# A change to a kernel

A Trainium2 kernel in raw Bass. Each change is traced through the code before it is run; then its result is given, and at the end why.

## The kernel

This version passes the check below. Parts that the changes do not touch are left out, as marked.

~~~python
from contextlib import ExitStack
import concourse.bass as bass
from concourse import mybir
F32 = mybir.dt.float32
I32 = mybir.dt.int32
BF16 = mybir.dt.bfloat16
ALU = mybir.AluOpType
ACT = mybir.ActivationFunctionType
AX = mybir.AxisListType
RMAX = bass.bass_isa.ReduceOp.max
P = 128
D = 64
GT = 4
BT = 8
BE = BT * P
W = 64
SLOTS = 4
# ... lines 18 to 22 left out
class Shapes:
    def __init__(self, n_nodes, n_edges, r0, r1):
        self.N, self.E, self.R0, self.R1 = n_nodes, n_edges, r0, r1
        self.NG = -(-n_nodes // (GT * P))
        self.NT = self.NG * GT
        self.NPAD = self.NT * P
        self.NWIN = max(self.NPAD, n_nodes + W)
        self.NREAL = -(-n_edges // BE)
        self.OVERLAP = self.NREAL * BE - n_edges
        self.ROUNDS = -(-self.NREAL // SLOTS)
        self.NB = self.ROUNDS * SLOTS
class Item:
    def __init__(self, i, k, slots, done, used):
        self.i, self.k, self.slots, self.done, self.used = i, k, slots, done, used
        self.slot, self.bank = k % slots, k % 2
        self.number = i * slots + k
    def exists(self, among=None):
        n = self.number
        return not isinstance(n, int) or (n >= 0 and (among is None or n < among))
    def first_use(self):
        return isinstance(self.number, int) and self.number < self.slots
    def count(self):
        return self.done + (self.k + 1)
    def slot_count(self, each):
        return (self.used + (self.k // self.slots + 1)) * each
    def back(self, lag):
        return Item(self.i, self.k - lag, self.slots, self.done, self.used)
def each_block(eng, sh, passes, step, drain=0, peeled=1, at_end=None):
    with eng.Fori(0, passes) as j:
        for i in range(peeled):
            done, used = eng.snap(j * sh.NB + i * SLOTS), eng.snap(j * sh.ROUNDS + i)
            for k in range(SLOTS):
                step(Item(i, k, SLOTS, done, used))
        with eng.Fori(peeled, sh.ROUNDS - 1) as i:
            done, used = eng.snap(j * sh.NB + i * SLOTS), eng.snap(j * sh.ROUNDS + i)
            for k in range(SLOTS):
                step(Item(i, k, SLOTS, done, used))
        done = eng.snap(j * sh.NB + (sh.NB - SLOTS))
        used = eng.snap(j * sh.ROUNDS + (sh.ROUNDS - 1))
        for k in range(SLOTS + drain):
# ... lines 63 to 82 stand in the diff
        @block.gpsimd
        def _(pool):
            nc.gpsimd.memset(m.ident[:, :], 0.0).then_inc(s_zero, 1)
            pool.wait_ge(s_zero, 1)
            nc.gpsimd.affine_select(out=m.ident[:, :], in_=m.ident[:, :], compare_op=ALU.not_equal, fill=1.0,
                                    base=0, pattern=[[-1, P]], channel_multiplier=1).then_inc(s_const, 1)
            nc.gpsimd.iota(m.iota[:, :], pattern=[[1, W]], base=0, channel_multiplier=0,
                           allow_small_or_imprecise_dtypes=True).then_inc(s_const, 1)
            nc.gpsimd.iota(m.lane[:, :], pattern=[[0, 1]], base=0, channel_multiplier=1,
                           allow_small_or_imprecise_dtypes=True).then_inc(s_const, 1)
# ... lines 93 to 99 stand in the diff
    loads_of = [4 * ((r > 0) + (n - r)) * 16 for n, r in zip(rows_of, real_of)]
    loaded = [sem(f"idx_loaded{q}") for q in range(2)]
    indexed, masked, turned = sem("idx_made"), sem("idx_masked"), sem("idx_turned")
    taken = [sem("idx_taken_v"), sem("idx_taken_s")]
    stored = [sem(f"idx_stored{q}") for q in range(2)]
    bounds, spans_ready = sem("idx_bounds"), sem("idx_spans")
# ... lines 106 to 258 stand in the diff
    eng.dma_start(dst[0:sh.N - whole * P, whole, :], dram[whole * P:sh.N, :]).then_inc(loaded, 16)
def layernorm_relu(nc, sem, sh, name, h, x, scratch, x_dram=None, h_dram=None):
    cleared, loaded, made, root, kept = (sem(f"{name}_{x}") for x in ("cleared", "loaded", "made", "root", "kept"))
    with ExitStack() as local:
        def sb(what):
            return local.enter_context(nc.sbuf_tensor(f"{name}_{what}", [P, sh.NT], F32))
        mean, var, std, rstd = sb("mean"), sb("var"), sb("std"), sb("rstd")
        wide = [P, sh.NT, D]
        with nc.Block() as block:
            @block.sync
            def _(sp):
                if x_dram is not None:
                    sp.wait_ge(cleared, 1)
                    load_nodes(sp, sh, x, x_dram, loaded)
                if h_dram is not None:
                    sp.wait_ge(made, 7)
                    sp.dma_start(h_dram.rearrange("(t p) d -> p t d", p=P), h[:, :, :]).then_inc(kept, 16)
                    sp.wait_ge(kept, 16)
            @block.vector
            def _(dve):
                v = nc.vector
                if x_dram is not None:
                    v.memset(x[:, sh.N // P:sh.NT, :], 0.0).then_inc(cleared, 1)
                    dve.wait_ge(loaded, 32)
                v.tensor_reduce(mean[:, :], x[:, :, :], AX.X, ALU.add).then_inc(made, 1)
                dve.wait_ge(made, 1)
                v.scalar_tensor_tensor(h[:, :, :], mean[:, :].unsqueeze(2).to_broadcast(wide), -1.0 / D, x[:, :, :],
                                       ALU.mult, ALU.add).then_inc(made, 1)
                dve.wait_ge(made, 2)
                v.tensor_tensor(scratch[:, :, :], h[:, :, :], h[:, :, :], ALU.mult).then_inc(made, 1)
                dve.wait_ge(made, 3)
                v.tensor_reduce(var[:, :], scratch[:, :, :], AX.X, ALU.add).then_inc(made, 1)
                dve.wait_ge(made, 4)
                v.tensor_scalar(std[:, :], var[:, :], 1.0 / D, LN_EPS, ALU.mult, ALU.add).then_inc(made, 1)
                dve.wait_ge(root, 1)
                v.reciprocal(rstd[:, :], std[:, :]).then_inc(made, 1)
                dve.wait_ge(made, 6)
                v.scalar_tensor_tensor(h[:, :, :], h[:, :, :], 0.0, rstd[:, :].unsqueeze(2).to_broadcast(wide),
                                       ALU.max, ALU.mult).then_inc(made, 1)
                dve.wait_ge(made, 7)
            @block.scalar
# ... lines 300 to 306 stand in the diff
    banks = n_rel // per_bank
    w_in, staged, turned, ht_ready, projected, rooted = (sem(f"{name}_{x}") for x in (
# ... lines 309 to 314 stand in the diff
            return local.enter_context(nc.sbuf_tensor(f"{name}_{what}", shape, F32))
        def psum(what, lanes, n):
            return [local.enter_context(nc.psum_tensor(f"{name}_{what}{q}", [lanes, 512], F32)) for q in range(n)]
        w = sb("w", [D, n_rel, D])
        w_root, b_root = sb("w_root", [D, D]), sb("b_root", [D, 1])
        h_tile = sb("h_tile", [P, 2, GT, D])
        ht = sb("ht", [D, 2, GT * P])
        rows = sb("rows", [P, 2, GT, n_rel, wide])
        ps_t = psum("ps_t", D, 2)
        ps_w = [psum(f"ps_w{u}", P, banks) for u in range(2)]
        ps_r = psum("ps_r", D, 2) if root is not None else None
        def columns(g):
            return bass.ds(g.number * (GT * P), GT * P)
        with nc.Block() as block:
            @block.sync
            def _(sp):
                sp.dma_start(w[:, :, :], weights.rearrange("r i o -> i r o")).then_inc(w_in, 16)
                if root is not None:
                    sp.dma_start(w_root[:, :], root).then_inc(w_in, 16)
                    sp.dma_start(b_root[:, :], bias.rearrange("(o a) -> o a", a=1)).then_inc(w_in, 16)
                def step(g):
                    sp.wait_ge(rows_ready, g.count() * GT)
                    if with_h:
                        sp.wait_ge(copies_ready, g.count())
# ... lines 339 to 352 stand in the diff
                def turn(g):
                    if g.back(2).exists():
                        pe.wait_ge(ht_ready, g.back(2).count())
                    pe.wait_ge(staged, g.count())
                    hold(pe, m)
                    for u in range(GT):
                        last = nc.tensor.transpose(ps_t[g.slot][:, u * P:(u + 1) * P], h_tile[:, g.slot, u, :],
                                                   m.ident[:, :])
                    last.then_inc(turned, 1)
                def project(g):
                    pe.wait_ge(ht_ready, g.count())
                    if root is not None:
                        if g.back(2).exists():
# ... lines 366 to 369 left out
                    for u in range(GT):
                        if u >= 2 or g.back(1).exists():
                            pe.wait_ge(rows_ready, (g.done + g.k) * GT + (u - 1))
                        for b in range(banks):
                            last = nc.tensor.matmul(
                                ps_w[u % 2][b][:, 0:per_bank * D], ht[:, g.slot, u * P:(u + 1) * P],
                                w[:, b * per_bank:(b + 1) * per_bank, :].rearrange("i r o -> i (r o)"),
                                start=True, stop=True)
                        last.then_inc(projected, 1)
                def step(g):
                    if h is not None and g.exists(sh.NG):
# ... lines 381 to 387 stand in the diff
                    act.wait_ge(w_in, n_w)
                def copy_turned(g):
                    if g.back(2).exists():
                        act.wait_ge(projected, g.back(2).count() * GT)
                    if h is not None:
                        act.wait_ge(turned, g.count())
                        nc.scalar.copy(ht[:, g.slot, :], ps_t[g.slot][:, :]).then_inc(ht_ready, 1)
# ... lines 395 to 398 left out
                def copy_h(g):
                    if g.back(2).exists():
                        act.wait_ge(stored[g.slot], g.back(2).slot_count(16))
                    hold(act, m)
                    nc.scalar.copy(rows[:, g.slot, :, :, 0:D],
                                   h[:, bass.ds(g.number * GT, GT), :].unsqueeze(2).to_broadcast(
                                       [P, GT, n_rel, D])).then_inc(copies_ready, 1)
                def start_sums(g):
                    act.wait_ge(rooted, g.count())
                    hold(act, m)
                    nc.scalar.activation(m.sums[0:D, columns(g)], ps_r[g.slot][:, :], ACT.Identity,
                                         bias=b_root[:, :]).then_inc(sums_ready, 1)
                def step(g):
                    if g.exists(sh.NG):
                        copy_turned(g)
                        if with_h:
# ... lines 415 to 421 stand in the diff
                    if g.back(2).exists():
                        dve.wait_ge(stored[g.slot], g.back(2).slot_count(16))
                    for u in range(GT):
                        dve.wait_ge(projected, (g.done + g.k) * GT + (u + 1))
                        for b in range(banks):
                            last = nc.vector.tensor_copy(
# ... lines 428 to 434 stand in the diff
    if t.back(2).exists():
        pool.wait_ge(used, t.back(2).count())
        hold(pool, m)
    nc.gpsimd.tensor_copy(slots[:, t.slot, :, :], source).then_inc(staged, 1)
def passes_of(eng, m):
    span = eng.value_load(m.span_i[0:1, 0:1], min_val=0, max_val=m.max_span)
    return eng.snap(span // W + 1)
def near_or_far(eng, m, program):
    place = eng.value_load(m.span_i[0:1, 1:2], min_val=0, max_val=m.max_place)
    with eng.If(place < P):
        program(True)
    with eng.Else():
        program(False)
def next_windows(nc, dve, sh, m, moved, j):
    nc.vector.tensor_scalar(m.base_f[:, :], m.base_f[:, :], float(W), float(sh.N), ALU.add, ALU.min
                            ).then_inc(moved, 1)
    nc.vector.tensor_scalar(m.base_i[:, :], m.base_i[:, :], W, sh.N, ALU.add, ALU.min).then_inc(moved, 1)
    dve.wait_ge(moved, (j + 1) * 2)
def first_windows(nc, sem, m, name):
    spread = sem(f"{name}_windows")
    with nc.Block() as block:
        @block.sync
        def _(sp):
            sp.dma_start(m.base_f[:, :], m.base_f_dram.rearrange("b a -> (b a)").partition_broadcast(P)
                         ).then_inc(spread, 16)
            sp.dma_start(m.base_i[:, :], m.base_i_dram.rearrange("b a -> a b")).then_inc(spread, 16)
            sp.wait_ge(spread, 32)
def attention_edges(nc, sem, sh, m, table, edge_attr):
    loaded = [sem(f"att_loaded{q}") for q in range(SLOTS)]
# ... lines 464 to 473 left out
    with ExitStack() as local:
        def sb(name, shape, dt=F32):
            return local.enter_context(nc.sbuf_tensor(name, shape, dt))
        def psum(name):
            return [local.enter_context(nc.psum_tensor(f"{name}{q}", [P, 512], F32)) for q in range(2)]
# ... lines 479 to 481 left out
        near = sb("att_near", [P, SLOTS, BT, D])
# ... lines 483 to 493 left out
        ps_turn, ps_spread = (local.enter_context(nc.psum_tensor(n, [P, 512], F32)) for n in ("ps_turn", "ps_spread"))
        ps_place = local.enter_context(nc.psum_tensor("ps_place", [P, BE], F32))
# ... lines 496 to 627 left out
                    def step(b):
                        for stage, lag in stages:
                            if b.back(lag).exists(sh.NB):
                                stage(b.back(lag))
# ... lines 632 to 696 left out
                    def step(b):
                        for stage, lag in stages:
                            if b.back(lag).exists(sh.NB):
                                stage(b.back(lag))
# ... lines 701 to 708 left out
        def sb(name, shape):
            return local.enter_context(nc.sbuf_tensor(name, shape, F32))
# ... lines 711 to 721 left out
            def _(sp):
                sp.wait_ge(w_zero, 1)
                sp.dma_start(w_raw[0:D, 0:D], fc1).then_inc(w_in, 16)
                sp.dma_start(w_raw[D:P, D:P], fc2).then_inc(w_in, 16)
            @block.gpsimd
            def _(pool):
                each_group(pool, sh, lambda g: stage_group(
                    nc, pool, sh, m, g, sums_tile,
                    m.sums[:, bass.ds(g.number * (GT * P), GT * P)].rearrange("f (t p) -> f t p", p=P), staged, turned))
# ... lines 731 to 759 left out
                def step(g):
                    for stage, lag in ((turn_sums, 0), (turn_pairs, 1), (mix, 2)):
                        if g.back(lag).exists(sh.NG):
                            stage(g.back(lag))
# ... lines 764 to 779 left out
                def step(g):
                    for stage, lag in ((copy_pairs, 1), (leaks, 2)):
                        if g.back(lag).exists(sh.NG):
                            stage(g.back(lag))
# ... lines 784 to 814 left out
                def step(g):
                    for stage, lag in ((neighbours, 0), (residual, 2)):
                        if g.back(lag).exists(sh.NG):
                            stage(g.back(lag))
                each_group(dve, sh, step, drain=2, peeled=2)
                dve.wait_ge(kept, sh.NG)
def relation_edges(nc, sem, sh, m, name, table):
    loaded = [sem(f"{name}_loaded{q}") for q in range(SLOTS)]
# ... lines 823 to 826 left out
    with ExitStack() as local:
        def sb(what, shape, dt=F32):
            return local.enter_context(nc.sbuf_tensor(f"{name}_{what}", shape, dt))
# ... lines 830 to 832 left out
        ps_sum = [local.enter_context(nc.psum_tensor(f"{name}_ps{q}", [D, 512], F32)) for q in range(2)]
# ... lines 834 to 836 left out
            def _(sp):
                def step(b):
                    if not b.first_use():
                        sp.wait_ge(summed, b.back(SLOTS).count())
                    sp.dma_start(rows[:, b.slot, :, :].rearrange("p a t -> p (a t)"),
                                 m.rows_dram[bass.ds(b.number, 1), :, :].rearrange("b p c -> p (b c)")
                                 ).then_inc(loaded[b.slot], 16)
                each_block(sp, sh, passes_of(sp, m), step, at_end=lambda j: sp.wait_ge(summed, (j + 1) * sh.NB))
# ... lines 845 to 873 left out
                def step(b):
                    if b.exists(sh.NB):
                        one_hot(b)
                    if b.back(1).exists():
                        add_sums(b.back(1))
# ... lines 879 to 882 left out
            def _(pe):
                def step(b):
                    pe.wait_ge(alike_ready, b.count())
                    pe.wait_ge(src_in[b.slot], b.slot_count(16 * BT))
                    if b.back(2).exists():
                        pe.wait_ge(added, b.back(2).count())
                    for t in range(BT):
                        last = nc.tensor.matmul(ps_sum[b.bank][:, 0:W], msg[:, b.slot, t, :], alike[:, b.slot, t, :],
                                                start=(t == 0), stop=(t == BT - 1))
                    last.then_inc(summed, 1)
                each_block(pe, sh, passes_of(pe, m), step)
def output(nc, sem, sh, m, x, out):
    staged, turned, ready, stored = (sem("out_" + x) for x in ("staged", "turned", "ready", "stored"))
    whole = sh.N // (GT * P)
    with ExitStack() as local:
        sums_tile = local.enter_context(nc.sbuf_tensor("sums_tile_out", [D, 2, GT, P], F32))
        ps = [local.enter_context(nc.psum_tensor(f"out_ps{q}", [P, 512], F32)) for q in range(2)]
        with nc.Block() as block:
            @block.gpsimd
            def _(pool):
                each_group(pool, sh, lambda g: stage_group(
                    nc, pool, sh, m, g, sums_tile,
                    m.sums[0:D, bass.ds(g.number * (GT * P), GT * P)].rearrange("f (t p) -> f t p", p=P), staged, turned))
            @block.tensor
            def _(pe):
                def step(g):
                    if g.back(2).exists():
                        pe.wait_ge(ready, g.back(2).count())
                    pe.wait_ge(staged, g.count())
                    hold(pe, m)
                    for u in range(GT):
                        last = nc.tensor.transpose(ps[g.slot][:, u * D:(u + 1) * D], sums_tile[:, g.slot, u, :],
                                                   m.ident[0:D, 0:D])
                    last.then_inc(turned, 1)
                each_group(pe, sh, step)
            @block.vector
            def _(dve):
                def step(g):
                    dve.wait_ge(turned, g.count())
                    xx = x[:, bass.ds(g.number * GT, GT), :]
                    nc.vector.tensor_tensor(xx, xx, ps[g.slot][:, 0:GT * D].rearrange("p (t d) -> p t d", d=D),
                                            ALU.add).then_inc(ready, 1)
                each_group(dve, sh, step)
            @block.sync
            def _(sp):
                def step(g):
                    sp.wait_ge(ready, g.count())
                    sp.dma_start(out[bass.ds(g.number * (GT * P), GT * P), :].rearrange("(t p) d -> p t d", p=P),
                                 x[:, bass.ds(g.number * GT, GT), :]).then_inc(stored, 16)
                each_group(sp, sh, step, groups=whole)
                sp.wait_ge(ready, sh.NG)
                tiles, dmas = sh.N // P, whole
                if tiles > whole * GT:
                    sp.dma_start(out[whole * GT * P:tiles * P, :].rearrange("(t p) d -> p t d", p=P),
                                 x[:, whole * GT:tiles, :]).then_inc(stored, 16)
                    dmas += 1
                if sh.N > tiles * P:
                    sp.dma_start(out[tiles * P:sh.N, :], x[0:sh.N - tiles * P, tiles, :]).then_inc(stored, 16)
                    dmas += 1
                sp.wait_ge(stored, 16 * dmas)
class Shared:
    pass
def build(nc, x, src, dst, edge_attr, type0, type1, w_rel, fc1, fc2, w1, root1, b1, w2, root2, b2, out):
    sh = Shapes(x.shape[0], src.shape[0], w_rel.shape[0], w1.shape[0])
    m = Shared()
    m.max_span = sh.N - 1
    m.max_place = sh.N * sh.R0
    m.rows_dram = nc.dram_tensor("edge_rows", (sh.NB, P, 4 * BT), I32, kind="Internal").ap()
    m.near_dram = nc.dram_tensor("edge_near", (sh.NB, BE), BF16, kind="Internal").ap()
    m.near_base_dram = nc.dram_tensor("near_base_int", (sh.NB, BT), I32, kind="Internal").ap()
    m.base_i_dram = nc.dram_tensor("base_int", (sh.NB, 1), I32, kind="Internal").ap()
    m.base_f_dram = nc.dram_tensor("base_float", (sh.NB, 1), F32, kind="Internal").ap()
    table0 = nc.dram_tensor("table0", (sh.NPAD, sh.R0, 2 * D), F32, kind="Internal").ap()
    table1 = nc.dram_tensor("table1", (sh.NPAD, sh.R1, D), F32, kind="Internal").ap()
    h_dram = nc.dram_tensor("h0", (sh.NPAD, D), F32, kind="Internal").ap()
    with ExitStack() as ctx:
        def sem(name):
            return ctx.enter_context(nc.semaphore(name))
        def sb(name, shape, dt=F32):
            return ctx.enter_context(nc.sbuf_tensor(name, shape, dt))
        m.held = sem("held")
        m.ident, m.ones, m.iota = sb("ident", [P, P]), sb("ones", [P, P]), sb("iota", [P, W])
        m.lane, m.ones_bf = sb("lane", [P, 1]), sb("ones_bf", [1, P], BF16)
        m.base_i, m.base_f = sb("base_i", [1, sh.NB], I32), sb("base_f", [P, sh.NB])
        m.span_i = sb("span_i", [1, 2], I32)
# ... lines 968 to 978 stand in the diff
        with nc.sbuf_tensor("h_b", wide, F32) as h_b, nc.sbuf_tensor("sq_b", wide, F32) as sq_b:
            reloaded = sem("reloaded")
            x_clear = sem("x_clear")
            with nc.Block() as block:
                @block.vector
                def _(dve):
                    nc.vector.memset(x_b[:, sh.N // P:sh.NT, :], 0.0).then_inc(x_clear, 1)
                @block.sync
                def _(sp):
                    sp.dma_start(h_b[:, :, :], h_dram.rearrange("(t p) d -> p t d", p=P)).then_inc(reloaded, 16)
                    sp.wait_ge(x_clear, 1)
                    load_nodes(sp, sh, x_b, x, reloaded)
                    sp.wait_ge(reloaded, 48)
            attention_output(nc, sem, sh, m, x_b, h_b, fc1, fc2)
            layernorm_relu(nc, sem, sh, "ln1", h_b, x_b, sq_b)
            first_windows(nc, sem, m, "conv1")
            relation_table(nc, sem, sh, m, "tab1", table1, w1, sh.R1, h=h_b, root=root1, bias=b1)
        relation_edges(nc, sem, sh, m, "conv1", table1)
        first_windows(nc, sem, m, "conv2")
        relation_table(nc, sem, sh, m, "tab2", table1, w2, sh.R1, root=root2, bias=b2)
        relation_edges(nc, sem, sh, m, "conv2", table1)
        output(nc, sem, sh, m, x_b, out)
_INS = ["x", "src", "dst", "edge_attr_64", "edge_type_10", "edge_type_8", "L0_gnn_relation_weight",
# ... lines 1002 to 1018 left out
~~~

## The check

Each version is built for the chip and then run in the instruction-level simulator with its race detector on. The run must end, and the outputs must be finite and agree with the reference within bounds. A version can fail by a data race, a semaphore race, a deadlock, NaN or inf, wrong values, a read of memory that it has not written, or a refusal by the build. The simulator fills memory that was never written with NaN and refuses most reads of bytes that still belong to an earlier tile. The race detector takes semaphore waits and drains, with what follows from them, as order. Queue order serves between TensorE's matmuls and transposes, except in the row-tile case below; on another engine it does not order a compute instruction's write after an earlier compute instruction's read, whatever the distance. It also counts as data races, when nothing orders them, two engines on one PSUM bank and 32-partition quadrant, reads included; two matmuls from different row tiles of one tiling mode into one bank and quadrant; and two Pool instructions in which different Q7 cores both read or both write the same 16 partitions, the cores being counted from each operand's start partition. A wait on an engine's compute instruction covers its earlier compute instructions. Most reads of SBUF or PSUM bytes last written under another tensor's name are refused, padding included.

## Change 1, to the kernel above

~~~diff
--- before.py
+++ after.py
@@ -63,20 +63,36 @@
             step(Item(sh.ROUNDS - 1, k, SLOTS, done, used))
         if at_end:
             at_end(j)
-def each_group(eng, sh, step, drain=0, peeled=1, groups=None):
+def each_group(eng, sh, step, drain=0, peeled=1, groups=None, between=None, pieces=0):
     n = sh.NG if groups is None else groups
     rounds = n // 2
     peeled = min(peeled, rounds - 1)
     for i in range(peeled):
         for k in range(2):
             step(Item(i, k, 2, i * 2, i))
-    if rounds - 1 > peeled:
-        with eng.Fori(peeled, rounds - 1) as i:
-            for k in range(2):
-                step(Item(i, k, 2, i * 2, i))
+    done = peeled
+    for piece in range(pieces + 1):
+        until = peeled + (rounds - 1 - peeled) * (piece + 1) // (pieces + 1)
+        if until > done:
+            with eng.Fori(done, until) as i:
+                for k in range(2):
+                    step(Item(i, k, 2, i * 2, i))
+        done = until
+        if piece < pieces:
+            between(piece)
     last = rounds - 1
     for k in range(2 + n % 2 + drain):
         step(Item(last, k, 2, last * 2, last))
+class Beside:
+    def __init__(self, pieces):
+        self.pieces = pieces
+        self.before, self.piece, self.after = {}, {}, {}
+    def start(self, name):
+        self.before.get(name, lambda: None)()
+    def end(self, name):
+        self.after.get(name, lambda: None)()
+    def within(self, name):
+        return {"between": self.piece.get(name), "pieces": self.pieces}
 def constants(nc, sem, m):
     s_zero, s_const = sem("ident_zeroed"), sem("constants_ready")
     with nc.Block() as block:
@@ -93,7 +109,7 @@
             nc.gpsimd.memset(m.ones[:, :], 1.0).then_inc(s_const, 1)
             nc.gpsimd.memset(m.ones_bf[:, :], 1.0).then_inc(s_const, 1)
             pool.wait_ge(s_const, 5)
-def edge_indices(nc, sem, sh, m, src, dst, type0, type1):
+def edge_indices(nc, sem, sh, m, local, engines, src, dst, type0, type1):
     NG = -(-sh.NB // P)
     rows_of = [min(P, sh.NB - g * P) for g in range(NG)]
     real_of = [min(n, sh.NREAL - 1 - g * P) for g, n in enumerate(rows_of)]
@@ -106,153 +122,160 @@
     near_ready = sem("idx_near")
     span_lane, span_all_ready, span_int, spread = (sem("idx_" + x) for x in (
         "span_lane", "span_all", "span_int", "spread"))
-    with ExitStack() as local:
-        def sb(name, shape, dt):
-            return local.enter_context(nc.sbuf_tensor(name, shape, dt))
-        raws = [[sb(f"raw_{n}{q}", [P, BE], I32) for n in ("src", "dst", "type0", "type1")] for q in range(2)]
-        vals = [sb(f"val{q}", [P, 4, BE], F32) for q in range(2)]
-        turned_rows = [sb(f"rows_i{q}", [P, P, 4, BT], I32) for q in range(2)]
-        bmins, bmax = [sb(f"bmin{q}", [P, 1], F32) for q in range(2)], sb("bmax", [P, 1], F32)
-        span1, span_all = sb("span1", [P, 2], F32), sb("span_all", [P, 2], F32)
-        bmins_i = [sb(f"bmin_i{q}", [P, 1], I32) for q in range(2)]
-        spans = sb("spans", [P, 2, NG], F32)
-        tbase, tbases_i = sb("tbase", [P, BT], F32), [sb(f"tbase_i{q}", [P, BT], I32) for q in range(2)]
-        near, nears_bf = sb("near", [P, BE], F32), [sb(f"near_bf{q}", [P, BE], BF16) for q in range(2)]
-        ps = [local.enter_context(nc.psum_tensor(f"ps_turn{n}", [P, 4, P], F32)) for n in range(2)]
-        def take(eng, copy, g, t):
-            n = rows_of[g]
-            eng.wait_ge(turned, BT * g + t + 1)
-            rows_i = turned_rows[g % 2]
-            if g >= 2:
-                eng.wait_ge(stored[g % 2], 80 * (g // 2))
-            copy(rows_i[:, 0:n, 0:3, t], ps[t % 2][:, 0:3, 0:n].rearrange("p a b -> p b a")).then_inc(taken[t % 2], 1)
-            copy(rows_i[:, 0:n, 3, t].bitcast(F32), ps[t % 2][:, 3, 0:n]).then_inc(taken[t % 2], 1)
-        def take_all(eng, copy, g, first):
-            for t in range(first, BT, 2):
-                take(eng, copy, g, t)
-        with nc.Block() as block:
-            @block.sync
-            def _(sp):
-                def load(g):
-                    n, real = rows_of[g], real_of[g]
-                    if g >= 2:
-                        sp.wait_ge(indexed, 4 * (g - 1))
-                    for t, a in zip(raws[g % 2], (src, dst, type0, type1)):
-                        if real > 0:
-                            sp.dma_start(t[0:real, :], a[g * P * BE:(g * P + real) * BE].rearrange(
-                                "(b e) -> b e", e=BE)).then_inc(loaded[g % 2], 16)
-                        for row in range(real, n):
-                            sp.dma_start(t[row:row + 1, :], a[sh.E - BE:sh.E].rearrange("(b e) -> b e", e=BE)
-                                         ).then_inc(loaded[g % 2], 16)
-                def store(g):
-                    n, q = rows_of[g], g % 2
-                    sp.wait_ge(near_ready, 5 * (g + 1))
-                    sp.dma_start(m.near_dram[g * P:g * P + n, :], nears_bf[q][0:n, :]).then_inc(stored[q], 16)
-                    sp.dma_start(m.near_base_dram[g * P:g * P + n, :], tbases_i[q][0:n, :]).then_inc(stored[q], 16)
-                    sp.wait_ge(bounds, 2 * (g + 1))
-                    sp.dma_start(m.base_i_dram[g * P:g * P + n, :], bmins_i[q][0:n, :]).then_inc(stored[q], 16)
-                    sp.dma_start(m.base_f_dram[g * P:g * P + n, :], bmins[q][0:n, :]).then_inc(stored[q], 16)
-                    for s in taken:
-                        sp.wait_ge(s, BT * (g + 1))
-                    sp.dma_start(m.rows_dram[g * P:g * P + n, :, :].rearrange("b p c -> p b c"),
-                                 turned_rows[q][:, 0:n, :, :].rearrange("p b a t -> p b (a t)")
-                                 ).then_inc(stored[q], 16)
-                load(0)
-                for g in range(NG):
-                    if g + 1 < NG:
-                        load(g + 1)
-                    store(g)
-                for q in range(2):
-                    sp.wait_ge(stored[q], 80 * ((NG + 1 - q) // 2))
-                sp.dma_start(m.base_f[:, :], m.base_f_dram.rearrange("b a -> (b a)").partition_broadcast(P)
-                             ).then_inc(spread, 16)
-                sp.dma_start(m.base_i[:, :], m.base_i_dram.rearrange("b a -> a b")).then_inc(spread, 16)
-                sp.dma_start(m.near_base[:, :], m.near_base_dram.rearrange("(a b) t -> a (b t)", a=1)
-                             ).then_inc(spread, 16)
-                sp.wait_ge(spread, 48)
-            @block.vector
-            def _(dve):
-                v = nc.vector
-                v.memset(spans[:, :, :], 0.0).then_inc(spans_ready, 1)
-                dve.wait_ge(spans_ready, 1)
-                arrived = [0, 0]
-                for g in range(NG):
-                    n, q = rows_of[g], g % 2
-                    arrived[q] += loads_of[g]
-                    dve.wait_ge(loaded[q], arrived[q])
-                    if g >= 2:
-                        dve.wait_ge(turned, BT * (g - 1))
-                        dve.wait_ge(stored[q], 80 * (g // 2))
-                    r_src, r_dst, r_t0, r_t1 = (t[0:n, :] for t in raws[q])
-                    val, bmin, bmin_i, tbase_i, near_bf = vals[q], bmins[q], bmins_i[q], tbases_i[q], nears_bf[q]
-                    v.scalar_tensor_tensor(val[0:n, 0, :], r_src, float(sh.R0), r_t0, ALU.mult, ALU.add
-                                           ).then_inc(indexed, 1)
-                    v.scalar_tensor_tensor(val[0:n, 1, :], r_dst, float(sh.R0), r_t0, ALU.mult, ALU.add
-                                           ).then_inc(indexed, 1)
-                    v.scalar_tensor_tensor(val[0:n, 2, :], r_src, float(sh.R1), r_t1, ALU.mult, ALU.add
-                                           ).then_inc(indexed, 1)
-                    v.tensor_copy(val[0:n, 3, :], r_dst).then_inc(indexed, 1)
-                    dve.wait_ge(indexed, 4 * (g + 1))
-                    v.tensor_reduce(tbase[0:n, :], val[0:n, 3, :].rearrange("b (t p) -> b t p", p=P), AX.X, ALU.min
-                                    ).then_inc(near_ready, 1)
-                    v.tensor_reduce(bmax[0:n, :], val[0:n, 3, :], AX.X, ALU.max).then_inc(spans_ready, 1)
-                    dve.wait_ge(near_ready, 5 * g + 1)
-                    v.tensor_reduce(bmin[0:n, :], tbase[0:n, :], AX.X, ALU.min).then_inc(bounds, 1)
-                    dve.wait_ge(bounds, 2 * g + 1)
-                    v.tensor_copy(bmin_i[0:n, :], bmin[0:n, :]).then_inc(bounds, 1)
-                    v.tensor_scalar(tbase[0:n, :], tbase[0:n, :], float(sh.R0), float(sh.NPAD * sh.R0 - P),
-                                    ALU.mult, ALU.min).then_inc(near_ready, 1)
-                    dve.wait_ge(near_ready, 5 * g + 2)
-                    v.tensor_copy(tbase_i[0:n, :], tbase[0:n, :]).then_inc(near_ready, 1)
-                    v.tensor_tensor(near[0:n, :].rearrange("b (t p) -> b t p", p=P),
-                                    val[0:n, 1, :].rearrange("b (t p) -> b t p", p=P),
-                                    tbase[0:n, :].unsqueeze(2).to_broadcast([n, BT, P]), ALU.subtract
-                                    ).then_inc(near_ready, 1)
-                    dve.wait_ge(near_ready, 5 * g + 4)
-                    v.tensor_copy(near_bf[0:n, :], near[0:n, :]).then_inc(near_ready, 1)
-                    dve.wait_ge(spans_ready, 2 + 3 * g)
-                    v.tensor_tensor(spans[0:n, 0, g:g + 1], bmax[0:n, :], bmin[0:n, :], ALU.subtract
-                                    ).then_inc(spans_ready, 1)
-                    v.tensor_reduce(spans[0:n, 1, g:g + 1], near[0:n, :], AX.X, ALU.max).then_inc(spans_ready, 1)
-                    if g:
-                        take_all(dve, v.tensor_copy, g - 1, 0)
-                take_all(dve, v.tensor_copy, NG - 1, 0)
-                dve.wait_ge(spans_ready, 1 + 3 * NG)
-                v.tensor_reduce(span1[:, :], spans[:, :, :], AX.X, ALU.max).then_inc(span_lane, 1)
-                dve.wait_ge(span_all_ready, 1)
-                v.tensor_copy(m.span_i[:, :], span_all[0:1, :]).then_inc(span_int, 1)
-                dve.wait_ge(span_int, 1)
-            @block.scalar
-            def _(act):
-                for g in range(NG):
-                    take_all(act, nc.scalar.copy, g, 1)
-            @block.gpsimd
-            def _(pool):
-                g = NG - 1
-                pool.wait_ge(bounds, 2 * g + 1)
-                pool.wait_ge(spans_ready, 2 + 3 * g)
-                pool.wait_ge(near_ready, 5 * g + 1)
-                part = vals[g % 2][0:rows_of[g], 3, :]
-                nc.gpsimd.affine_select(out=part, in_=part, compare_op=ALU.is_ge, fill=-1.0,
-                                        base=real_of[g] * BE - sh.OVERLAP, pattern=[[1, BE]],
-                                        channel_multiplier=-BE).then_inc(masked, 1)
-                pool.wait_ge(span_lane, 1)
-                nc.gpsimd.partition_all_reduce(span_all[:, :], span1[:, :], P, RMAX).then_inc(span_all_ready, 1)
-            @block.tensor
-            def _(pe):
-                for g in range(NG):
-                    n = rows_of[g]
-                    pe.wait_ge(indexed, 4 * (g + 1))
-                    if g == NG - 1:
-                        pe.wait_ge(masked, 1)
-                    for t in range(BT):
-                        tile = BT * g + t
-                        if tile >= 2:
-                            pe.wait_ge(taken[t % 2], 2 * (tile // 2))
-                        for a in range(4):
-                            last = nc.tensor.transpose(ps[t % 2][:, a, 0:n], vals[g % 2][0:n, a, t * P:(t + 1) * P],
-                                                       m.ident[0:n, 0:n])
-                        last.then_inc(turned, 1)
+    def sb(name, shape, dt):
+        return local.enter_context(nc.sbuf_tensor(name, shape, dt))
+    raws = [[sb(f"raw_{n}{q}", [P, BE], I32) for n in ("src", "dst", "type0", "type1")] for q in range(2)]
+    vals = [sb(f"val{q}", [P, 4, BE], F32) for q in range(2)]
+    turned_rows = [sb(f"rows_i{q}", [P, P, 4, BT], I32) for q in range(2)]
+    bmins, bmax = [sb(f"bmin{q}", [P, 1], F32) for q in range(2)], sb("bmax", [P, 1], F32)
+    span1, span_all = sb("span1", [P, 2], F32), sb("span_all", [P, 2], F32)
+    bmins_i = [sb(f"bmin_i{q}", [P, 1], I32) for q in range(2)]
+    spans = sb("spans", [P, 2, NG], F32)
+    tbase, tbases_i = sb("tbase", [P, BT], F32), [sb(f"tbase_i{q}", [P, BT], I32) for q in range(2)]
+    near, nears_bf = sb("near", [P, BE], F32), [sb(f"near_bf{q}", [P, BE], BF16) for q in range(2)]
+    ps = [local.enter_context(nc.psum_tensor(f"ps_turn{n}", [P, 4, P], F32)) for n in range(2)]
+    def take(eng, copy, g, t):
+        n = rows_of[g]
+        eng.wait_ge(turned, BT * g + t + 1)
+        rows_i = turned_rows[g % 2]
+        if g >= 2:
+            eng.wait_ge(stored[g % 2], 80 * (g // 2))
+        copy(rows_i[:, 0:n, 0:3, t], ps[t % 2][:, 0:3, 0:n].rearrange("p a b -> p b a")).then_inc(taken[t % 2], 1)
+        copy(rows_i[:, 0:n, 3, t].bitcast(F32), ps[t % 2][:, 3, 0:n]).then_inc(taken[t % 2], 1)
+    def take_all(eng, copy, g, first):
+        for t in range(first, BT, 2):
+            take(eng, copy, g, t)
+    sp, dve, act, pool, pe = engines
+    v = nc.vector
+    work = Beside(NG + 1)
+    def load(g):
+        n, real = rows_of[g], real_of[g]
+        if g >= 2:
+            sp.wait_ge(indexed, 4 * (g - 1))
+        for t, a in zip(raws[g % 2], (src, dst, type0, type1)):
+            if real > 0:
+                sp.dma_start(t[0:real, :], a[g * P * BE:(g * P + real) * BE].rearrange(
+                    "(b e) -> b e", e=BE)).then_inc(loaded[g % 2], 16)
+            for row in range(real, n):
+                sp.dma_start(t[row:row + 1, :], a[sh.E - BE:sh.E].rearrange("(b e) -> b e", e=BE)
+                             ).then_inc(loaded[g % 2], 16)
+    def store(g):
+        n, q = rows_of[g], g % 2
+        sp.wait_ge(near_ready, 5 * (g + 1))
+        sp.dma_start(m.near_dram[g * P:g * P + n, :], nears_bf[q][0:n, :]).then_inc(stored[q], 16)
+        sp.dma_start(m.near_base_dram[g * P:g * P + n, :], tbases_i[q][0:n, :]).then_inc(stored[q], 16)
+        sp.wait_ge(bounds, 2 * (g + 1))
+        sp.dma_start(m.base_i_dram[g * P:g * P + n, :], bmins_i[q][0:n, :]).then_inc(stored[q], 16)
+        sp.dma_start(m.base_f_dram[g * P:g * P + n, :], bmins[q][0:n, :]).then_inc(stored[q], 16)
+        for s in taken:
+            sp.wait_ge(s, BT * (g + 1))
+        sp.dma_start(m.rows_dram[g * P:g * P + n, :, :].rearrange("b p c -> p b c"),
+                     turned_rows[q][:, 0:n, :, :].rearrange("p b a t -> p b (a t)")).then_inc(stored[q], 16)
+    def sync_before():
+        load(0)
+        if NG > 1:
+            load(1)
+    def sync_piece(g):
+        if g:
+            store(g - 1)
+            if g + 1 < NG:
+                load(g + 1)
+    def sync_after():
+        for q in range(2):
+            sp.wait_ge(stored[q], 80 * ((NG + 1 - q) // 2))
+        sp.dma_start(m.base_f[:, :], m.base_f_dram.rearrange("b a -> (b a)").partition_broadcast(P)
+                     ).then_inc(spread, 16)
+        sp.dma_start(m.base_i[:, :], m.base_i_dram.rearrange("b a -> a b")).then_inc(spread, 16)
+        sp.dma_start(m.near_base[:, :], m.near_base_dram.rearrange("(a b) t -> a (b t)", a=1)).then_inc(spread, 16)
+        sp.wait_ge(spread, 48)
+    def vector_before():
+        v.memset(spans[:, :, :], 0.0).then_inc(spans_ready, 1)
+        dve.wait_ge(spans_ready, 1)
+    def index(g):
+        n, q = rows_of[g], g % 2
+        dve.wait_ge(loaded[q], sum(loads_of[q:g + 1:2]))
+        if g >= 2:
+            dve.wait_ge(turned, BT * (g - 1))
+            dve.wait_ge(stored[q], 80 * (g // 2))
+        r_src, r_dst, r_t0, r_t1 = (t[0:n, :] for t in raws[q])
+        val, bmin, bmin_i, tbase_i, near_bf = vals[q], bmins[q], bmins_i[q], tbases_i[q], nears_bf[q]
+        v.scalar_tensor_tensor(val[0:n, 0, :], r_src, float(sh.R0), r_t0, ALU.mult, ALU.add
+                               ).then_inc(indexed, 1)
+        v.scalar_tensor_tensor(val[0:n, 1, :], r_dst, float(sh.R0), r_t0, ALU.mult, ALU.add
+                               ).then_inc(indexed, 1)
+        v.scalar_tensor_tensor(val[0:n, 2, :], r_src, float(sh.R1), r_t1, ALU.mult, ALU.add
+                               ).then_inc(indexed, 1)
+        v.tensor_copy(val[0:n, 3, :], r_dst).then_inc(indexed, 1)
+        dve.wait_ge(indexed, 4 * (g + 1))
+        v.tensor_reduce(tbase[0:n, :], val[0:n, 3, :].rearrange("b (t p) -> b t p", p=P), AX.X, ALU.min
+                        ).then_inc(near_ready, 1)
+        v.tensor_reduce(bmax[0:n, :], val[0:n, 3, :], AX.X, ALU.max).then_inc(spans_ready, 1)
+        dve.wait_ge(near_ready, 5 * g + 1)
+        v.tensor_reduce(bmin[0:n, :], tbase[0:n, :], AX.X, ALU.min).then_inc(bounds, 1)
+        dve.wait_ge(bounds, 2 * g + 1)
+        v.tensor_copy(bmin_i[0:n, :], bmin[0:n, :]).then_inc(bounds, 1)
+        v.tensor_scalar(tbase[0:n, :], tbase[0:n, :], float(sh.R0), float(sh.NPAD * sh.R0 - P),
+                        ALU.mult, ALU.min).then_inc(near_ready, 1)
+        dve.wait_ge(near_ready, 5 * g + 2)
+        v.tensor_copy(tbase_i[0:n, :], tbase[0:n, :]).then_inc(near_ready, 1)
+        v.tensor_tensor(near[0:n, :].rearrange("b (t p) -> b t p", p=P),
+                        val[0:n, 1, :].rearrange("b (t p) -> b t p", p=P),
+                        tbase[0:n, :].unsqueeze(2).to_broadcast([n, BT, P]), ALU.subtract
+                        ).then_inc(near_ready, 1)
+        dve.wait_ge(near_ready, 5 * g + 4)
+        v.tensor_copy(near_bf[0:n, :], near[0:n, :]).then_inc(near_ready, 1)
+        dve.wait_ge(spans_ready, 2 + 3 * g)
+        v.tensor_tensor(spans[0:n, 0, g:g + 1], bmax[0:n, :], bmin[0:n, :], ALU.subtract
+                        ).then_inc(spans_ready, 1)
+        v.tensor_reduce(spans[0:n, 1, g:g + 1], near[0:n, :], AX.X, ALU.max).then_inc(spans_ready, 1)
+    def vector_piece(g):
+        if g:
+            take_all(dve, v.tensor_copy, g - 1, 0)
+        if g < NG:
+            index(g)
+    def vector_after():
+        dve.wait_ge(spans_ready, 1 + 3 * NG)
+        v.tensor_reduce(span1[:, :], spans[:, :, :], AX.X, ALU.max).then_inc(span_lane, 1)
+        dve.wait_ge(span_all_ready, 1)
+        v.tensor_copy(m.span_i[:, :], span_all[0:1, :]).then_inc(span_int, 1)
+        dve.wait_ge(span_int, 1)
+    def scalar_piece(g):
+        if g:
+            take_all(act, nc.scalar.copy, g - 1, 1)
+    def gpsimd_piece(g):
+        if g == NG:
+            g -= 1
+            pool.wait_ge(bounds, 2 * g + 1)
+            pool.wait_ge(spans_ready, 2 + 3 * g)
+            pool.wait_ge(near_ready, 5 * g + 1)
+            part = vals[g % 2][0:rows_of[g], 3, :]
+            nc.gpsimd.affine_select(out=part, in_=part, compare_op=ALU.is_ge, fill=-1.0,
+                                    base=real_of[g] * BE - sh.OVERLAP, pattern=[[1, BE]],
+                                    channel_multiplier=-BE).then_inc(masked, 1)
+    def gpsimd_after():
+        pool.wait_ge(span_lane, 1)
+        nc.gpsimd.partition_all_reduce(span_all[:, :], span1[:, :], P, RMAX).then_inc(span_all_ready, 1)
+    def tensor_piece(g):
+        if not g:
+            return
+        g -= 1
+        n = rows_of[g]
+        pe.wait_ge(indexed, 4 * (g + 1))
+        if g == NG - 1:
+            pe.wait_ge(masked, 1)
+        for t in range(BT):
+            tile = BT * g + t
+            if tile >= 2:
+                pe.wait_ge(taken[t % 2], 2 * (tile // 2))
+            for a in range(4):
+                last = nc.tensor.transpose(ps[t % 2][:, a, 0:n], vals[g % 2][0:n, a, t * P:(t + 1) * P],
+                                           m.ident[0:n, 0:n])
+            last.then_inc(turned, 1)
+    work.before = {"sync": sync_before, "vector": vector_before}
+    work.piece = {"sync": sync_piece, "vector": vector_piece, "scalar": scalar_piece, "gpsimd": gpsimd_piece,
+                  "tensor": tensor_piece}
+    work.after = {"sync": sync_after, "vector": vector_after, "gpsimd": gpsimd_after}
+    return work
 def load_nodes(eng, sh, dst, dram, loaded):
     whole = sh.N // P
     eng.dma_start(dst[:, 0:whole, :], dram[0:whole * P, :].rearrange("(t p) d -> p t d", p=P)).then_inc(loaded, 16)
@@ -300,7 +323,8 @@
             def _(act):
                 act.wait_ge(made, 5)
                 nc.scalar.activation(std[:, :], std[:, :], ACT.Sqrt).then_inc(root, 1)
-def relation_table(nc, sem, sh, m, name, table, weights, n_rel, h=None, with_h=False, root=None, bias=None):
+def relation_table(nc, sem, sh, m, name, table, weights, n_rel, h=None, with_h=False, root=None, bias=None,
+                   beside=None):
     wide = (2 * D) if with_h else D
     off = wide - D
     per_bank = n_rel // 2 if n_rel * D > 512 else n_rel
@@ -309,6 +333,7 @@
         "weights", "staged", "turned", "ht", "projected", "rooted"))
     sums_ready, rows_ready, copies_ready = (sem(f"{name}_{x}") for x in ("sums", "rows", "copies"))
     stored = [sem(f"{name}_stored{q}") for q in range(2)]
+    beside = beside or Beside(0)
     n_w = 16 * (1 if root is None else 3)
     with ExitStack() as local:
         def sb(what, shape):
@@ -339,14 +364,18 @@
                     sp.dma_start(table[columns(g), :, :].rearrange("(t p) r d -> p t (r d)", p=P),
                                  rows[:, g.slot, :, :, :].rearrange("p t r d -> p t (r d)")
                                  ).then_inc(stored[g.slot], 16)
-                each_group(sp, sh, step)
+                beside.start("sync")
+                each_group(sp, sh, step, **beside.within("sync"))
                 sp.wait_ge(stored[0], 16 * ((sh.NG + 1) // 2))
                 sp.wait_ge(stored[1], 16 * (sh.NG // 2))
+                beside.end("sync")
             if h is not None:
                 @block.gpsimd
                 def _(pool):
                     each_group(pool, sh, lambda g: stage_group(
-                        nc, pool, sh, m, g, h_tile, h[:, bass.ds(g.number * GT, GT), :], staged, turned))
+                        nc, pool, sh, m, g, h_tile, h[:, bass.ds(g.number * GT, GT), :], staged, turned),
+                        **beside.within("gpsimd"))
+                    beside.end("gpsimd")
             @block.tensor
             def _(pe):
                 pe.wait_ge(w_in, n_w)
@@ -381,7 +410,7 @@
                         turn(g)
                     if g.back(1).exists():
                         project(g.back(1))
-                each_group(pe, sh, step, drain=1)
+                each_group(pe, sh, step, drain=1, **beside.within("tensor"))
             @block.scalar
             def _(act):
                 if root is not None:
@@ -415,7 +444,7 @@
                             copy_h(g)
                     if root is not None and g.back(1).exists():
                         start_sums(g.back(1))
-                each_group(act, sh, step, drain=1 if root is not None else 0)
+                each_group(act, sh, step, drain=1 if root is not None else 0, **beside.within("scalar"))
             @block.vector
             def _(dve):
                 def step(g):
@@ -428,7 +457,9 @@
                                 rows[:, g.slot, u, b * per_bank:(b + 1) * per_bank, off:wide],
                                 ps_w[u % 2][b][:, 0:per_bank * D].rearrange("p (r o) -> p r o", o=D))
                         last.then_inc(rows_ready, 1)
-                each_group(dve, sh, step)
+                beside.start("vector")
+                each_group(dve, sh, step, **beside.within("vector"))
+                beside.end("vector")
 def hold(eng, m):
     eng.sem_inc(m.held)
 def stage_group(nc, pool, sh, m, t, slots, source, staged, used):
@@ -968,11 +999,13 @@
         m.near_base = sb("near_base", [1, sh.NB * BT], I32)
         wide = [P, sh.NT, D]
         constants(nc, sem, m)
-        edge_indices(nc, sem, sh, m, src, dst, type0, type1)
-        with nc.sbuf_tensor("x_a", wide, F32) as x_a, nc.sbuf_tensor("h_a", wide, F32) as h_a, \
-                nc.sbuf_tensor("sq_a", wide, F32) as sq_a:
-            layernorm_relu(nc, sem, sh, "ln0", h_a, x_a, sq_a, x_dram=x, h_dram=h_dram)
-            relation_table(nc, sem, sh, m, "tab0", table0, w_rel, sh.R0, h=h_a, with_h=True)
+        with nc.sbuf_tensor("h_a", wide, F32) as h_a:
+            with nc.sbuf_tensor("x_a", wide, F32) as x_a, nc.sbuf_tensor("sq_a", wide, F32) as sq_a:
+                layernorm_relu(nc, sem, sh, "ln0", h_a, x_a, sq_a, x_dram=x, h_dram=h_dram)
+            with ExitStack() as local:
+                engines = (nc.sync, nc.vector, nc.scalar, nc.gpsimd, nc.tensor)
+                indices = edge_indices(nc, sem, sh, m, local, engines, src, dst, type0, type1)
+                relation_table(nc, sem, sh, m, "tab0", table0, w_rel, sh.R0, h=h_a, with_h=True, beside=indices)
         m.sums = sb("sums", [P, sh.NWIN])
         attention_edges(nc, sem, sh, m, table0, edge_attr)
         x_b = sb("x_b", wide)
~~~

### Trace

1. The diff, hunk by hunk.
   - `each_group`: gains `between` and `pieces`. The middle Fori is cut into `pieces + 1` Foris, with `between(piece)` after each of the first `pieces`. New class `Beside`.
   - `edge_indices`: loses its own Block. Its buffers (`raws`, `vals`, `turned_rows`, `near` and others, `ps_turn0/1`) live in the caller's `local`. Its programs become before/piece/after functions over `loaded`, `indexed`, `near_ready`, `bounds`, `turned`, `taken`, `stored`, `spans_ready`, `masked`.
   - `relation_table`: gains `beside`, called on all five engines around or inside the group loops.
   - `build`: `h_a` is allocated outermost. `x_a` and `sq_a` are freed before the index buffers, and the index work runs inside tab0's Block.

2. PSUM room. `ps_turn0/1` are [P, 4, P] F32, which is 2048 bytes, one bank each. In tab0 `ps_t` is 2 banks. With relation type 10, n_rel*D = 640 > 512, so `per_bank` = 5, `banks` = 2 and `ps_w` is 4 banks. `root` is None, so `ps_r` takes none. The sum is 2 + 2 + 4 = 8 banks, which is exactly PSUM's eight. Each tensor is a whole bank, so table and index work never meet in one bank.

3. SBUF room. Index buffers: raws 8*4096 = 32768, vals 2*16384 = 32768, turned_rows 2*16384 = 32768, near 4096, near_bf 4096, about 104 KiB with the small ones. tab0: w 2560, h_tile 4096, ht 4096, rows 2*4*10*128*4 = 40960, about 50.5 KiB. `h_a` takes 256*NT bytes. N and E are not printed, so the total cannot be formed. For N near 10000, NT = 80 gives 20 KiB, and about 175 KiB plus constants lies well below the roughly 208 KiB that the Trainium skill's SBUF page gives as usable.

4. First writes of the new overlap. Are reused bytes of `x_a` or `sq_a` read under an index name before being written? `raws` rows 0:n are loaded before `index` reads `t[0:n, :]`, guarded by `dve.wait_ge(loaded[q], sum(loads_of[q:g + 1:2]))`. For g = 0 that is loads_of[0]; for g = 2 it is loads_of[0] + loads_of[2], the same as the old running `arrived`. `spans` is memset in `vector_before`, with its wait. `span1` is fully written by the reduce, and `span_all` by the all-reduce. Closed.

5. Order of pieces among the index programs alone. Call the index group count G, so `pieces` = G + 1 and p runs 0..G.
   - Vector piece p: take_all(p-1), then index(p) if p < G.
   - Scalar piece p: take_all(p-1).
   - Tensor piece p: transposes of group p-1.
   - Sync piece p: store(p-1), load(p+1) if p+1 < G; loads 0 and 1 come before.
   - Pool piece G: the mask.
   
   Tensor piece 1 waits `indexed` >= 4, made by index(0) in vector piece 0. index(2) waits `turned` >= 8 from tensor piece 1 and `stored[0]` >= 80 from store(0) in sync piece 1. The mask waits for bounds made in vector piece G-1. Taken alone, every need is met by an earlier piece or the same piece.

6. Does the same hold once table steps stand between the pieces? This requires each engine's position in the table pipeline at a boundary. Example: sh.NG = 20, rounds = 10, peeled = 1, G = 2, pieces = 3. `until = peeled + (rounds - 1 - peeled) * (piece + 1) // (pieces + 1)` gives 1 + 8*1//4 = 3, then 5, 7, 9. Before piece 0 the steps run over items 0..5, before piece 1 items 0..9, before piece 2 items 0..13.

7. Vector before its piece 1: steps 0..9, each with `dve.wait_ge(projected, (g.done + g.k) * GT + (u + 1))`. Item 9 has done = 8, k = 1, so it needs `projected` 37, 38, 39 and 40. Those increments belong to project(9).

8. TensorE before its piece 1: step(g) is `turn(g)` and then `if g.back(1).exists(): project(g.back(1))`. After steps 0..9 it has turned 0..9 but projected only 0..8, so `projected` = 9*4 = 36. project(9) is issued in step(10), which follows `between(1)` in TensorE's program. The tensor call, `each_group(pe, sh, step, drain=1, **beside.within("tensor"))`, uses the same boundaries as vector and allows nothing for the lag.

9. Is this one-item lag harmless at piece 0? `tensor_piece(0)` returns at `if not g: return`, so TensorE goes on to step(6), projects item 5 and brings `projected` to 24. Vector finishes item 5 and reaches its piece 0, where index(0) needs only `loaded`, sent by `sync_before`. `indexed` becomes 4. Piece 0 passes.

10. Piece 1 on TensorE, g = 0. `pe.wait_ge(indexed, 4)` is met. With G = 1 it would also wait `masked`, from the pool's mask, whose inputs are from index(0). Tiles 0 and 1 go into `ps[0]` and `ps[1]` without a wait, so `turned` = 2. At t = 2, tile = 2: `pe.wait_ge(taken[t % 2], 2 * (tile // 2))` asks `taken[0]` >= 2.

11. Who increments `taken[0]`? Only even t: `take_all(dve, v.tensor_copy, g - 1, 0)` in `vector_piece(1)`. The scalar's `take_all(act, nc.scalar.copy, g - 1, 1)` raises only `taken[1]`. Vector is still in item 9 with `projected` = 36, waiting for 37 as step 7 shows. It cannot enter piece 1 until TensorE runs step(10). TensorE cannot run step(10) until `taken[0]` >= 2. The cycle is closed.

12. Could other sizes avoid it? At any piece 1 the last item before the boundary is L = 2*until - 1. TensorE has projected through L-1; vector needs project(L). When the Foris before a boundary are empty, the peeled round alone gives L = 1 and the same gap. BT = 8 always yields tile 2, and G >= 1 always yields piece 1. The omitted lines 366 to 369 sit in project's `root` branch and cannot move project(L) ahead of `between`. More timing slack changes nothing, because each engine runs its own stream in order.

13. Remaining places. Scalar's `copy_turned(g)` needs `turned` of g and `projected` of g-2, both ready at the boundary, so scalar reaches its piece and takes tile 1. Sync at item 9 needs `rows_ready` 40 and stalls behind vector. The pool's mask comes at piece G. None of these raises `taken[0]` or `projected`. The two semaphores called `turned` are distinct (`idx_turned`, `tab0_turned`), so no stray count frees a wait.

14. Weighing. Names, banks and index counts close; the SBUF total stays unformed but looks roomy. The fault met first, on every schedule, is in tab0. TensorE in index piece 1 waits for vector's evacuation of `ps_turn0`, while vector waits for the projection that TensorE delays to the step after that piece. The forecast is a deadlock.

Verdict before the run: it deadlocks (chance of passing: 3 in 100).

### Result

The version deadlocked.

~~~text
DeadlockException: Deadlock detected!
simulate(): machine quiescent with 48 timeline(s) still parked — deadlock:
  core 0 I-1281: parked on SemWait { wait: SyncWait { sync_type: semaphore, id: 112, ant_name: Some("idx_turned"), wait_mode: sem_ge_imm, wait_value: Some(4), wait_reg: None }, receive_overhead_ns: 8 }
  core 0 I-1633: parked on SemWait { wait: SyncWait { sync_type: semaphore, id: 128, ant_name: Some("tab0_projected"), wait_mode: sem_ge_reg, wait_value: None, wait_reg: Some("DVE_tmp_1630") }, receive_overhead_ns: 7 }
  core 0 I-175: parked on SemWait { wait: SyncWait { sync_type: semaphore, id: 131, ant_name: Some("tab0_rows"), wait_mode: sem_ge_reg, wait_value: None, wait_reg: Some("SP_tmp_172") }, receive_overhead_ns: 0 }
  core 0 I-436: parked on SemWait { wait: SyncWait { sync_type: semaphore, id: 126, ant_name: Some("tab0_turned"), wait_mode: sem_ge_reg, wait_value: None, wait_reg: Some("Pool_tmp_433") }, receive_overhead_ns: 8 }
[cut]
~~~

## Trying a fix

Steps 7, 8, 10 and 11 found this cycle. `DVE_tmp_1630` on `tab0_projected` is vector's wait. `idx_turned` at 4 is scalar's at t = 3. `SP_tmp_172` on `tab0_rows` is sync's, step 13. TensorE's line is cut. Vector and sync need TensorE's one-item lag at every boundary.

~~~diff
--- before.py
+++ after.py
@@ -366,5 +366,6 @@
                                  ).then_inc(stored[g.slot], 16)
                 beside.start("sync")
-                each_group(sp, sh, step, **beside.within("sync"))
+                each_group(sp, sh, lambda g: step(g.back(1)) if g.back(1).exists() else None, drain=1,
+                           **beside.within("sync"))
                 sp.wait_ge(stored[0], 16 * ((sh.NG + 1) // 2))
                 sp.wait_ge(stored[1], 16 * (sh.NG // 2))
@@ -459,5 +460,6 @@
                         last.then_inc(rows_ready, 1)
                 beside.start("vector")
-                each_group(dve, sh, step, **beside.within("vector"))
+                each_group(dve, sh, lambda g: step(g.back(1)) if g.back(1).exists() else None, drain=1,
+                           **beside.within("vector"))
                 beside.end("vector")
 def hold(eng, m):
~~~

Before a boundary after item L, vector now needs only project(L-1), which TensorE has issued, and sync needs only those rows, even where no step stands between two pieces. `copy_h` of L needs the store of L-2, also issued. The drain step handles the last item. In the first Fori round item 1 waits at most for `stored` of at least 0, which is harmless. Remaining risks are dynamic slices at 2i-1 and a hidden race in the overlapped index work. Chance of passing: 85 in 100.

The patched version passed the check.

The run confirms that the lag on vector and sync cures the deadlock, and no hidden race showed; the patched version was not run on a chip. "Vector and sync need TensorE's one-item lag at every boundary" is too wide: where a round lies between cuts 0 and 1, vector passes piece 0 without it, and sync can need it only where no round lies between two cuts. Neither hunk ran alone. The overlap stays; the lag also reaches `tab1` and `tab2`, which do not need it.

## Why change 1 failed

Each engine meets its waits in the order of its own stream, so work inserted at a cut must not hold back what another engine needs before its own cut while the inserted work waits for what that engine does only from its cut on. The rule comes from the code; the Trainium skill's page on debugging hangs names unsatisfiable waits as a cause, so a chip would hang too. The earlier kernel ran the index work in its own Block, before the table.

The trace in hindsight. Steps 7, 8, 10 and 11 decided it. The result bears out step 13 for scalar, which had taken tile 1, and for sync, held on the table's rows.

Step 3 is false in "h_tile 4096": [P, 2, GT, D] in F32 is 2*4*64*4 = 2048 bytes. The four table buffers it lists are therefore 49664 bytes, 48.5 KiB and not "about 50.5 KiB" (`w_root` and `b_root`, allocated even without a root, add 260 bytes), and the example total is about 172.5 KiB, not 175. Nothing rested on it.

Steps 2 and 3 took 10 relations from an input name, and steps 3 and 6 assumed sizes (N near 10000, NG = 20, G = 2). Step 12 freed the finding from them, but its "any piece 1" is too wide: with `sh.NG` at 2 or 3, `rounds` is 1 and `peeled` becomes 0, so no item stands before a cut and the gap does not arise. The run was not such a case, since vector was parked in the table's pipeline. The doubt over room is settled: the build accepted the kernel.

To carry over. When work is inserted at a common cut in several engines' pipelined loops, compare each engine's lag at the cut. No engine may still need, before the cut, something a lagging engine produces only after it while the inserted work waits the other way.
